# A change to a kernel

A Trainium2 kernel in Tile for eight cores. Each change is traced through the code before it is run; then its result is given, and at the end why.

## The inputs

From the reference program:

~~~python
kernel_name = 'mk_adaln_d1_jaxref_r8_361d2b'
~~~

The reference program's inputs, by name, type and shape, before any split over the cores:

~~~text
L0_attn_x: bfloat16 [2, 1024, 256]
L0_attn_wq: bfloat16 [256, 2048]
L0_attn_bq: bfloat16 [2048]
L0_attn_wkv: bfloat16 [256, 1024]
L0_attn_bkv: bfloat16 [1024]
L0_attn_wo: bfloat16 [2048, 256]
L0_ffn_gate_w: bfloat16 [8, 256]
L0_ffn_expert_w: bfloat16 [8, 256, 256]
L0_ffn_expert_b: bfloat16 [8, 256]
L0_c: bfloat16 [2, 256]
L0_wmod: bfloat16 [256, 1536]
~~~

## The kernel

This version passes the check below. Parts that the changes do not touch are left out, as marked.

~~~python
import ml_dtypes
import numpy as np
import concourse.bass as bass
from concourse import mybir
BF = mybir.dt.bfloat16
F32 = mybir.dt.float32
ALU = mybir.AluOpType
ACT = mybir.ActivationFunctionType
T = 1024
E = 256
D = 128
NH = 4
SCALE = float(1.0 / np.sqrt(128.0))
EPS = 1e-5
RL_MIN = 1e-30
RL_MAX = 1e30
def input_shard_spec():
    grp = ("core_b", "hbm")
    return {
        "L0_attn_x": ("core_a", None, None),
        "L0_attn_wq": (None, grp),
        "L0_attn_bq": (grp,),
        "L0_attn_wkv": (None, grp),
        "L0_attn_bkv": (grp,),
        "L0_attn_wo": (grp, None),
        "L0_ffn_expert_w": (("core_a", "core_b", "hbm"), None, None),
    }
def _bf(a):
    return np.ascontiguousarray(a, dtype=np.float32).astype(ml_dtypes.bfloat16)
def _pe_t():
    pos = np.arange(T, dtype=np.float32)[:, None]
    i = np.arange(0, D, 2, dtype=np.float32)
    inv_freq = np.exp(-(np.log(np.float32(10000.0)) * i / np.float32(D))).astype(np.float32)
    ang = pos * inv_freq
    pe = np.zeros((T, D), dtype=np.float32)
    pe[:, 0::2] = np.sin(ang)
    pe[:, 1::2] = np.cos(ang)
    return _bf(pe.T)
def _sel():
    s = np.zeros((5, 128, 128), dtype=np.float32)
    for q in range(128):
        s[4, q, (q % 8) * 16 + q // 8] = 1.0
    for t in range(4):
        for k in range(128):
            b, i = k // 64, k % 16
            s[t, k, b * 64 + t * 16 + i] = 1.0
    return _bf(s.transpose(1, 0, 2))
def kernel(tc, ins, outs):
# ... lines 49 to 58 left out
    with (
        tc.sbuf_pool(name="const", bufs=1) as cp,
        tc.sbuf_pool(name="work", bufs=2) as wp,
        tc.sbuf_pool(name="pp", bufs=14) as pp,
        tc.psum_pool(name="psS", bufs=3) as psS,
        tc.psum_pool(name="psO", bufs=1) as psO,
        tc.psum_pool(name="psM", bufs=2) as psM,
    ):
        V, S, P, G = nc.vector, nc.scalar, nc.tensor, nc.gpsimd
        x_sb = cp.tile([128, 8, E], BF, name="x_sb")
        x_res = cp.tile([128, 8, E], BF, name="x_res")
        c3 = cp.tile([3, E], BF, name="c3")
        wmod_sb = cp.tile([128, 2, 6 * E], BF, name="wmod_sb")
        wkv_sb = cp.tile([128, 2, 256], BF, name="wkv_sb")
        wq_sb = cp.tile([128, 2, 512], BF, name="wq_sb")
        peT = cp.tile([128, T], BF, name="peT")
        b6 = cp.tile([6, D], BF, name="b6")
        ew_sb = cp.tile([128, 2, E], BF, name="ew_sb")
        wo_sb = cp.tile([128, NH, E], BF, name="wo_sb")
        gw_sb = cp.tile([128, E], BF, name="gw_sb")
        eb_sb = cp.tile([128, E], BF, name="eb_sb")
        wbz = [cp.tile([128, 128], BF, name=f"wbz{p}") for p in range(2)]
        sel = cp.tile([128, 5, 128], BF, name="sel")
        ident = cp.tile([128, 128], BF, name="ident")
        ones_bf = cp.tile([128, 128], BF, name="ones_bf")
        eps_t = cp.tile([128, 1], F32, name="eps_t")
        warm = cp.tile([128, 512], BF, name="warm")
        s6 = cp.tile([128, 2, 8], BF, name="s6")
        sg = cp.tile([128, 2, 4], F32, name="sg")
        modT = cp.tile([128, 16, 4], F32, name="modT")
        ca1 = cp.tile([128, 2], F32, name="ca1")
        gT = cp.tile([128, 2, 2, 4], F32, name="gT")
        gc1 = cp.tile([128, 2, 2, 4], F32, name="gc1")
        gc2 = cp.tile([128, 2, 2, 4], F32, name="gc2")
        hT = [cp.tile([128, T], BF, name=f"hT{k}") for k in range(2)]
        mv = cp.tile([128, 8, 2], F32, name="mv")
        rstd = cp.tile([128, 8], F32, name="rstd")
        xn = cp.tile([128, 8, E], BF, name="xn")
        bT = cp.tile([128, 8], F32, name="bT")
        KT = cp.tile([128, T], BF, name="KT")
        QT = cp.tile([128, NH, T], BF, name="QT")
        rla = cp.tile([128, 8, NH], F32, name="rla")
        Va = cp.tile([128, 8, 130], BF, name="Va")
        wo_ga = cp.tile([128, NH, E], BF, name="wo_ga")
        gaR = cp.tile([128, E], BF, name="gaR")
        gwT = cp.tile([128, 2, 8], BF, name="gwT")
        bmask = cp.tile([128, 2], F32, name="bmask")
        sb2 = cp.tile([128, 2, 128], BF, name="sb2")
        sbe = cp.tile([2, E], BF, name="sbe")
        sbG = cp.tile([2, 8, E], BF, name="sbG")
        sbr = cp.tile([16, E], BF, name="sbr")
        sgR = cp.tile([128, 8], F32, name="sgR")
        selm = cp.tile([128, 4, 128], BF, name="selm")
        qident = cp.tile([128, 128], BF, name="qident")
        sbW = cp.tile([128, E], BF, name="sbW")
        gbR = cp.tile([128, E], F32, name="gbR")
        cbR = cp.tile([128, E], F32, name="cbR")
        sbR = cp.tile([128, E], F32, name="sbR")
        WeT = cp.tile([128, 8, 2, E], BF, name="WeT")
        ewT = cp.tile([128, 2, E], BF, name="ewT")
        PIECES = ((0, 4, E), (4, 3, E + 2), (7, 1, E + 4))
        pay = [cp.tile([128, n * w], BF, name=f"pay{q}") for q, n, w in PIECES]
        rcv = [cp.tile([128, n * w], BF, name=f"rcv{q}") for q, n, w in PIECES]
        fin = [cp.tile([128, 8, E], BF, name=f"fin{p}") for p in range(2)]
        mine = [cp.tile([128, E], BF, name=f"mine{p}") for p in range(2)]
        rcv_s = [cp.tile([128, 4 * E], BF, name=f"rcv_s{p}") for p in range(2)]
        fin_s = [cp.tile([128, 8, E], BF, name=f"fin_s{p}") for p in range(2)]
        mine_s = [cp.tile([128, E], BF, name=f"mine_s{p}") for p in range(2)]
        xb = x[0, :, :].rearrange("(n p) e -> p n e", p=128)
        wmod_r = wmod[:, :].rearrange("(k p) n -> p k n", p=128)
        with tc.collective(
            replica_groups=[list(range(8))],
            shared_outs=[WeT[:], sbG[:]] + [t[:] for t in rcv + fin + rcv_s + fin_s],
            sems=14,
        ) as cc, tc.manual_schedule():
            def all_gather(dst, src, sem):
                inc = cc.remote_dma_broadcast_einops(dst, src, remote_sem=sem, repeat="R p f -> S p R f")
                cc.wait_inc(sem, inc, acquire=[dst])
            def all_to_all(dst, src, sem):
                inc = cc.remote_dma_broadcast_einops(dst, src, remote_sem=sem, rearrange="R (S i) f -> S (R i) f")
                cc.wait_inc(sem, inc, acquire=[dst])
            S.preload_act_table_set("natural_log_exp_and_others")
            pid = nc.scalar.partition_id()
            nc.sync.dma_start(out=x_sb[:, 0:2, :], in_=xb[:, 0:2, :])
            nc.sync.dma_start(out=c3[1:3, :], in_=c[:, :])
            nc.sync.dma_start(out=x_sb[:, 2:4, :], in_=xb[:, 2:4, :])
            nc.scalar.dma_start(out=c3[0:1, :], in_=c[bass.ds(pid // 4, 1), :])
            nc.sync.dma_start(out=wmod_sb[:, :, 0:512], in_=wmod_r[:, :, 0:512])
            nc.sync.dma_start(out=wkv_sb[:], in_=wkv[:, :].rearrange("(k p) n -> p k n", p=128))
            nc.sync.dma_start(out=x_sb[:, 4:8, :], in_=xb[:, 4:8, :])
            nc.sync.dma_start(out=wq_sb[:], in_=wq[:, :].rearrange("(k p) n -> p k n", p=128))
            nc.sync.dma_start(out=peT[:, 0:512], in_=pe_d[:, 0:512])
            nc.sync.dma_start(out=wmod_sb[:, :, 512:768], in_=wmod_r[:, :, 512:768])
            nc.sync.dma_start(out=wo_sb[:], in_=wo[:, :].rearrange("(h p) n -> p h n", p=128))
            nc.sync.dma_start(out=peT[:, 512:1024], in_=pe_d[:, 512:1024])
            nc.sync.dma_start(out=sel[:], in_=sel_d[:])
            nc.sync.dma_start(out=ew_sb[:], in_=ew[0, :, :].rearrange("(k p) d -> p k d", p=128))
            nc.sync.dma_start(out=wmod_sb[:, :, 768:1536], in_=wmod_r[:, :, 768:1536])
            for n in range(8):
                nc.sync.dma_start(
                    out=x_res[:, n, :], in_=x[0, n * 128 : (n + 1) * 128, :].rearrange("(i s) e -> s i e", s=8)
                )
            G.memset(ones_bf[:], 1.0)
            G.memset(eps_t[:], EPS)
            G.affine_select(
                out=ident[:], in_=ones_bf[:], pattern=[[1, 128]], compare_op=ALU.is_equal, fill=0.0, base=0,
                channel_multiplier=-1,
            )
            nc.gpsimd.dma_start(out=b6[0:4, :], in_=bq[:].rearrange("(h p) -> h p", p=128))
            nc.gpsimd.dma_start(out=b6[4:6, :], in_=bkv[:].rearrange("(o p) -> o p", o=2))
            G.memset(Va[:, :, 128:130], 1.0)
            G.memset(bmask[:], 0.0)
            G.memset(bmask[0:64, 0:1], 1.0)
            G.memset(bmask[64:128, 1:2], 1.0)
            def warm_up(n, pool=psM, tag="m"):
                pw = pool.tile([128, 512], F32, tag=tag, name="ps_warm")
                for _ in range(n):
                    P.matmul(pw[:], lhsT=warm[:, 0:128], rhs=warm[:], start=True, stop=True)
            def mod_matmuls(lo, hi, pool=psM, tag="m"):
                psm = pool.tile([128, 512], F32, tag=tag, name="ps_mod")
                for ch in range(lo, hi):
                    for k in range(2):
                        P.matmul(
                            psm[:, (ch - lo) * 8 : (ch - lo) * 8 + 6],
                            lhsT=wmod_sb[:, k, ch * 128 : (ch + 1) * 128],
                            rhs=s6[:, k, 0:6],
                            start=(k == 0),
                            stop=(k == 1),
                        )
                v = psm[:, 0 : (hi - lo) * 8].rearrange("p (n c) -> p n c", c=8)
                hi_t = cp.tile([128, 8, 4], F32, name=f"modhi{lo}")
                V.tensor_copy(hi_t[:, 0 : hi - lo, 0:3], v[:, :, 0:3])
                return v, hi_t
            def mod_finish(lo, hi, v, hi_t):
                V.tensor_tensor(modT[:, lo:hi, 0:3], hi_t[:, 0 : hi - lo, 0:3], v[:, :, 3:6], ALU.add)
            reps = {}
            def rep_of(name, src, own=False):
                reps[name] = []
                for k in range(2):
                    t = cp.tile([128, 128], BF, name=f"rep_{name}{k}")
                    if own:
                        G.tensor_copy(t[:], src[:, k, 0:1].broadcast_to([128, 128]))
                    else:
                        G.tensor_copy(
                            t[:].rearrange("p (b m) -> p b m", b=2),
                            src[:, k, 1:3].unsqueeze(2).broadcast_to([128, 2, 64]),
                        )
                    reps[name].append(t)
            def row_of(name):
                psr = psM.tile([128, 512], F32, tag="m", name="ps_row")
                for k in range(2):
                    P.matmul(
                        psr[:, k * 128 : (k + 1) * 128], lhsT=reps[name][k][:], rhs=ident[:], start=True, stop=True
                    )
                return psr[:, 0:E]
            def stats(ns):
                sts = []
                for n in ns:
                    st = wp.tile([128, 6], F32, tag="st", bufs=4, name="st")
                    V.bn_stats(st[:], x_sb[:, n, :])
                    sts.append(st)
                for n, st in zip(ns, sts):
                    V.bn_aggr(mv[:, n, :], st[:])
            def rstd_of(dst, var):
                t1 = wp.tile([128, 8], F32, tag="lnv", name="lnv")
                n = dst.shape[1]
                S.activation(t1[:, 0:n], var, ACT.Ln, bias=eps_t[:])
                S.activation(dst, t1[:, 0:n], ACT.Exp, scale=-0.5)
            def normalise(n, eng=V):
                eng.tensor_scalar(
                    xn[:, n, :], x_sb[:, n, :], mv[:, n, 0:1], rstd[:, n : n + 1], ALU.subtract, ALU.mult
                )
            pst = {}
            def ln_transposes(n, w, pool=psM, tags=("m", "m")):
                if n % w == 0:
                    for k in range(2):
                        pst[k] = pool.tile([128, w * 128], BF, tag=tags[k], name=f"ps_t{k}")
                c = (n % w) * 128
                for k in range(2):
                    P.transpose(pst[k][:, c : c + 128], xn[:, n, k * 128 : (k + 1) * 128], ident[:])
            def hT_evac(cs, both=False):
                V.tensor_scalar(hT[0][:, cs], pst[0][:], ca1[:, 0:1], modT[:, 0, 0:1], ALU.mult, ALU.add)
                if both:
                    V.tensor_scalar(hT[1][:, cs], pst[1][:], ca1[:, 1:2], modT[:, 1, 0:1], ALU.mult, ALU.add)
                else:
                    S.activation(hT[1][:, cs], pst[1][:], ACT.Identity, bias=modT[:, 1, 0:1], scale=ca1[:, 1:2])
            def proj(cs, w, dst, bias, eng, pool, tag):
                n = cs.stop - cs.start
                ps = pool.tile([128, 512], F32, tag=tag, name="ps_qk")
                for k in range(2):
                    P.matmul(
                        ps[:, 0:n], lhsT=w[:, k, :], rhs=hT[k][:, cs], start=(k == 0), stop=(k == 1 and eng != "act")
                    )
                if eng == "dve":
                    V.scalar_tensor_tensor(dst, ps[:, 0:n], bias, peT[:, cs], ALU.add, ALU.add)
                elif eng == "act":
                    P.matmul(ps[:, 0:n], lhsT=ident[:], rhs=peT[:, cs], start=False, stop=True)
                    S.activation(dst, ps[:, 0:n], ACT.Identity, bias=bias)
                else:
                    t = wp.tile([128, 512], BF, tag="qb", bufs=3, name="qb")
                    S.activation(t[:], ps[:], ACT.Identity, bias=bias)
                    V.tensor_tensor(dst, t[:], peT[:, cs], ALU.add)
            def k_proj(cs, eng, pool=psM, tag="m"):
                proj(cs, wkv_sb[:, :, 0:128], KT[:, cs], bT[:, 4:5], eng, pool, tag)
            def q_proj(cs, h, eng, pool=psS, tag="S"):
                proj(cs, wq_sb[:, :, h * 128 : (h + 1) * 128], QT[:, h, cs], bT[:, h : h + 1], eng, pool, tag)
            def v_proj(n0, n1, eng, pool=psM, tag="m"):
                psv = pool.tile([128, n1 - n0, 128], F32, tag=tag, name="ps_v")
                for n in range(n0, n1):
                    for k in range(2):
                        P.matmul(
                            psv[:, n - n0, :], lhsT=hT[k][:, n * 128 : (n + 1) * 128], rhs=wkv_sb[:, k, 128:256],
                            start=(k == 0), stop=(k == 1),
                        )
                if eng == "dve":
                    V.tensor_copy(Va[:, n0:n1, 0:128], psv[:])
                else:
                    S.copy(Va[:, n0:n1, 0:128], psv[:])
            pts = {}
            acc_o = {}
            LAST_BANK = ((0, 0), (0, 1), (1, 0), (0, 2))
            def s_unit(qt, kb):
                pss = psS.tile([128, 512], F32, tag="S", name="ps_s")
                P.matmul(
                    pss[:], lhsT=KT[:, kb * 128 : (kb + 1) * 128], rhs=QT[:, :, qt * 128 : (qt + 1) * 128],
                    start=True, stop=True,
                )
                pt = pp.tile([128, 512], BF, tag="P", name="pt")
# ... lines 287 to 294 left out
            def pv_unit(qt, kb, first, last):
                if first:
                    acc_o[0] = psO.tile([128, 512], F32, tag="oA", name="ps_oA")
                    acc_o[1] = psO.tile([128, 512], F32, tag="oB", name="ps_oB")
                pt = pts.pop((qt, kb))
                for h in range(NH):
                    i, c = LAST_BANK[h] if qt == 7 else (h // 2, h % 2)
                    P.matmul(
                        acc_o[i][:, c * 129 : c * 129 + 129],
                        lhsT=pt[:, h * 128 : (h + 1) * 128],
                        rhs=Va[:, kb, 0:129],
                        start=(first and c == 0),
                        stop=last,
                        skip_group_check=True,
                    )
            at_of, aT_of = {}, {}
            def o_evac(qt):
                at, rls, ovs = [], [], []
                for i in range(2):
                    ov = acc_o[i][:, 0:258].rearrange("p (h c) -> p h c", h=2)
                    rl = rla[:, qt, 2 * i : 2 * i + 2]
                    V.reciprocal(rl, ov[:, :, 128])
                    rls.append(rl)
                    ovs.append(ov)
                for i in range(2):
                    t = wp.tile([128, 2, 128], BF, tag=f"at{i}", name="at")
# ... lines 321 to 329 left out
            def o_transposes(qt):
                at = at_of.pop(qt)
                aT = [wp.tile([128, 2, 128], BF, tag=f"aT{i}", bufs=4, name="aT") for i in range(2)]
                psa = psM.tile([128, NH, 128], BF, tag="m", name="ps_at")
                for h in range(NH):
                    P.transpose(psa[:, h, :], at[h // 2][:, h % 2, :], sel[:, 4, :])
                for i in range(2):
                    V.tensor_scalar(aT[i][:], psa[:, 2 * i : 2 * i + 2, :], bT[:, 5:6], None, ALU.add)
                aT_of[qt] = aT
            def last_evac():
# ... lines 340 to 343 left out
                at01 = cp.tile([128, 2, 128], BF, name="at01")
                at2 = cp.tile([128, 128], BF, name="at2")
                at3 = cp.tile([128, 128], BF, name="at3")
# ... lines 347 to 352 left out
            def last_transposes(at01, at2, at3):
                aT01 = cp.tile([128, 2, 128], BF, name="aT01")
                aT2 = cp.tile([128, 128], BF, name="aT2")
                aT3 = cp.tile([128, 128], BF, name="aT3")
                pa = psM.tile([128, 2, 128], BF, tag="m", name="ps_a01")
                pb = psS.tile([128, 128], BF, tag="S", name="ps_a2")
                pc = psM.tile([128, 128], BF, tag="m", name="ps_a3")
# ... lines 360 to 367 left out
            def last_proj(aT):
                hf = E // 2
                ps = [psO.tile([128, 512], F32, tag="oAoB"[2 * i : 2 * i + 2], name="ps_lp") for i in range(2)]
                P.matmul(ps[1][:, 0:hf], lhsT=qident[:], rhs=x_res[:, 7, hf:E], start=True, stop=False)
                for i in (1, 0):
                    for h in range(NH):
                        P.matmul(
                            ps[i][:, 0:hf], lhsT=aT[h], rhs=wo_ga[:, h, i * hf : (i + 1) * hf],
                            start=(h == 0 and i == 0), stop=(h == NH - 1),
                        )
                V.scalar_tensor_tensor(
                    pay[2][:, 0:hf], x_res[:, 7, 0:hf], 0.25, ps[0][:, 0:hf], ALU.mult, ALU.add,
                    accum_out=pay[2][:, E : E + 1],
                )
                with nc.allow_low_precision(reason="the row sums travel as bf16, like the rows"):
                    S.activation(
                        pay[2][:, hf:E], ps[1][:, 0:hf], ACT.Identity, accum_out=pay[2][:, E + 1 : E + 2]
                    )
            def out_proj(qt):
# ... lines 387 to 390 left out
                psp = psM.tile([128, 512], F32, tag="m", name="ps_p")
# ... lines 392 to 400 left out
            WOVEN, SLOW = range(2)
            def moe(p, mode, src, mine, fin, sems):
                ps1 = psM.tile([128, 512], F32, tag="m", name="ps_x1")
# ... lines 404 to 406 left out
                st = wp.tile([128, 6], F32, tag="st", bufs=4, name="st2")
                V.bn_stats(st[:], ps1[:, 0:E])
                mv2 = wp.tile([128, 2], F32, tag="mv2", name="mv2")
                V.bn_aggr(mv2[:], st[:])
                yield
                rs2 = wp.tile([128, 1], F32, tag="rs2", name="rs2")
                rstd_of(rs2[:], mv2[:, 1:2])
                xc = wp.tile([128, E], F32, tag="xc", name="xc")
                V.scalar_tensor_tensor(xc[:], ps1[:, 0:E], mv2[:, 0:1], cbR[:], ALU.subtract, ALU.mult)
                yield
                x1 = wp.tile([128, E], BF, tag="x1", name="x1")
                S.copy(x1[:], ps1[:, 0:E])
                h2 = wp.tile([128, E], BF, tag="h2", name="h2")
# ... lines 420 to 422 left out
                if mode == WOVEN:
                    pst2 = psM.tile([128, 2, 128], BF, tag="m", name="ps_h2")
                    for k in range(2):
                        P.transpose(pst2[:, k, :], h2[:, k * 128 : (k + 1) * 128], ident[:])
                    t = wp.tile([128, 2, 128], BF, tag="h2Tw", name="h2Tw")
                    V.tensor_copy(t[:], pst2[:])
                    h2T = [t[:, 0, :], t[:, 1, :]]
                else:
                    for k in range(2):
                        pst2 = psM.tile([128, 128], BF, tag="m", name="ps_h2")
                        P.transpose(pst2[:], h2[:, k * 128 : (k + 1) * 128], ident[:])
                        t = wp.tile([128, 128], BF, tag=f"h2T{k}", name=f"h2T{k}")
# ... lines 435 to 440 left out
                psg = psM.tile([128, 512], F32, tag="m", name="ps_g")
                for k in range(2):
                    P.matmul(psg[:, 0:8], lhsT=h2T[k], rhs=gwT[:, k, :], start=(k == 0), stop=(k == 1))
                def y_mm(j):
                    if mode == WOVEN and j % 2 == 0:
                        psy = psO.tile([128, 512], F32, tag="acc", name="ps_y")
                    elif mode == WOVEN:
                        psy = psM.tile([128, 512], F32, tag="m", name="ps_y")
                    else:
                        psy = psS.tile([128, 512], F32, tag="S", name="ps_y")
# ... lines 451 to 459 left out
                lg_t = wp.tile([128, 8], F32, tag="lg", name="lg")
                V.tensor_copy(lg_t[:], psg[:, 0:8])
                lg = lg_t[:]
                mx = wp.tile([128, 8], F32, tag="mx", name="mx")
                V.max(mx[:], lg)
                nm = wp.tile([128, 1], F32, tag="nm", name="nm")
                V.tensor_scalar(nm[:], mx[:, 0:1], -1.0, None, ALU.mult)
                ee = wp.tile([128, 8], F32, tag="ee", name="ee")
                S.activation(ee[:], lg, ACT.Exp, bias=nm[:])
                yield
                ww = wp.tile([128, 8], F32, tag="ww", name="ww")
                sm = wp.tile([128, 1], F32, tag="sm", name="sm")
                V.scalar_tensor_tensor(ww[:], lg, mx[:, 1:2], ee[:], ALU.is_ge, ALU.mult, accum_out=sm[:])
                (V if mode == WOVEN else G).tensor_copy(wbz[0][:, 0:8], ww[:])
                psw = psM.tile([128, 128], BF, tag="m", name="ps_w")
                wT = wp.tile([128, 128], BF, tag="wT", name="wT")
                t1 = wp.tile([128, E], BF, tag="t1", name="t1")
                acc = wp.tile([128, E], F32, tag="acc", name="acc")
                def y_add(j):
                    for i in range(2):
                        e = 2 * j + i
                        y = psy[j][:, i * E : (i + 1) * E]
                        if e == 0:
                            V.tensor_scalar(acc[:], y, ww[:, 0:1], None, ALU.mult)
                        else:
                            V.scalar_tensor_tensor(acc[:], y, ww[:, e : e + 1], acc[:], ALU.mult, ALU.add)
# ... lines 486 to 495 left out
                if mode == WOVEN:
                    psy[3] = psS.tile([128, 512], F32, tag="S", name="ps_y")
# ... lines 498 to 503 left out
                    y7 = cp.tile([128, E], BF, name="y7")
# ... lines 505 to 508 left out
                    psb = psS.tile([128, 512], F32, tag="S", name="ps_acc")
                else:
# ... lines 511 to 513 left out
                    psb = psM.tile([128, 512], F32, tag="m", name="ps_acc")
                P.matmul(psb[:, 0:E], lhsT=wT[:], rhs=eb_sb[:], start=True, stop=(mode != WOVEN))
                if mode == WOVEN:
                    P.matmul(psb[:, 0:E], lhsT=ident[:], rhs=y7[:], start=False, stop=True)
                V.scalar_tensor_tensor(acc[:], psb[:, 0:E], 1.0, acc[:], ALU.mult, ALU.add)
                V.scalar_tensor_tensor(t1[:], acc[:], sm[:], gbR[:], ALU.mult, ALU.mult)
                yield
                V.tensor_tensor(mine[p][:], t1[:], x1[:], ALU.add)
                all_gather(fin[p][:], mine[p][:], sems[0])
            def fill(n):
                if n:
                    pw = psO.tile([128, 512], F32, tag="acc", name="ps_fill")
                for _ in range(n):
                    P.matmul(pw[:, 0:E], lhsT=ident[:], rhs=warm[:, 0:E], start=True, stop=True)
            def moe_last(src):
                ps1 = [psM.tile([128, 512], F32, tag="m", name=f"ps_x{i}") for i in range(2)]
                def x1_mm(t):
                    for c in (E, E + 1):
                        P.matmul(
                            ps1[0][:, E : E + 1], lhsT=selm[:, t, :], rhs=src[t][:, c : c + 1],
                            start=(t == 0 and c == E), stop=(t == 3 and c > E), skip_group_check=True,
                        )
                    for i in range(2):
                        P.matmul(
                            ps1[i][:, 0:E], lhsT=sel[:, t, :], rhs=src[t][:, 0:E], start=(t == 0 and i == 1),
                            stop=(t == 3), skip_group_check=True,
                        )
                for t in range(3):
# ... lines 542 to 544 left out
                mean = cp.tile([128, 1], F32, name="mean")
                V.tensor_copy(mean[:], ps1[0][:, E : E + 1])
                xc = wp.tile([128, E], BF, tag="h2", name="xcb")
                V.scalar_tensor_tensor(xc[:], ps1[0][:, 0:E], ps1[0][:, E : E + 1], cbR[:], ALU.subtract, ALU.mult)
                junk = cp.tile([128, E], BF, name="junk")
                ssq = cp.tile([128, 1], F32, name="ssq")
                S.activation(junk[:], ps1[1][:, 0:E], ACT.Square, bias=mean[:], scale=-1.0, accum_out=ssq[:])
                lnv = cp.tile([128, 1], F32, name="lnv2")
                rs = cp.tile([128, 1], F32, name="rs")
                std = cp.tile([128, 1], F32, name="std")
# ... lines 555 to 557 left out
                bstd = cp.tile([128, 2], BF, name="bstd")
# ... lines 559 to 561 left out
                pst2 = psS.tile([128, 2, 128], BF, tag="S", name="ps_h2")
                for k in range(2):
                    P.transpose(pst2[:, k, :], xc[:, k * 128 : (k + 1) * 128], ident[:])
                xT = cp.tile([128, 2, 128], BF, name="xT")
                V.tensor_copy(xT[:], pst2[:])
                fill(FILL[4])
                psg = psS.tile([128, 512], F32, tag="S", name="ps_g")
                for k in range(2):
                    P.matmul(psg[:, 0:8], lhsT=xT[:, k, :], rhs=gwT[:, k, :], start=(k == 0), stop=(k == 1))
                psw = psM.tile([128, 128], BF, tag="m", name="ps_w")
                yp = []
                for j, (pool, tag) in enumerate(((psS, "S"), (psO, "oA"), (psO, "oB"), (psS, "S"), (psM, "m"))):
                    yp.append(pool.tile([128, 512], F32, tag=tag, name="ps_y"))
                def y(e):
                    return yp[e // 2][:, (e % 2) * E : (e % 2) * E + E] if e < 6 else yp[e - 3][:, 0:E]
                def y_mm(j):
                    es = slice(2 * j, 2 * j + 2) if j < 3 else slice(j + 3, j + 4)
                    n = (es.stop - es.start) * E
                    for k in range(2):
                        P.matmul(
                            yp[j][:, 0:n], lhsT=xT[:, k, :], rhs=WeT[:, es, k, :], start=(k == 0), stop=(k == 1)
                        )
                for j in range(4):
                    y_mm(j)
                x1 = cp.tile([128, E], BF, name="x1b")
                S.copy(x1[:], ps1[1][:, 0:E])
                rsv = cp.tile([128, 1], F32, name="rsv")
                V.tensor_copy(rsv[:], rs[:])
                lg_t = wp.tile([128, 8], F32, tag="lg", name="lg")
                V.scalar_tensor_tensor(lg_t[:], psg[:, 0:8], rsv[:], sgR[:], ALU.mult, ALU.add)
                lg = lg_t[:]
                mx = wp.tile([128, 8], F32, tag="mx", name="mx")
                V.max(mx[:], lg)
                dl = cp.tile([128, 8], F32, name="dl")
                V.tensor_scalar(dl[:], lg, mx[:, 0:1], None, ALU.subtract)
                ee = wp.tile([128, 8], F32, tag="ee", name="ee")
                S.activation(ee[:], dl[:], ACT.Exp)
                ys = cp.tile([128, 8, E], BF, name="ys")
                dg = cp.tile([128, 2, 128], BF, name="dg")
                V.tensor_copy(ys[:, 0, :], y(0))
                S.copy(ys[:, 2, :], y(2))
                ww = wp.tile([128, 8], F32, tag="ww", name="ww")
                sm = wp.tile([128, 1], F32, tag="sm", name="sm")
                V.scalar_tensor_tensor(ww[:], lg, mx[:, 1:2], ee[:], ALU.is_ge, ALU.mult, accum_out=sm[:])
                G.tensor_tensor(
                    wbz[1][:, 0:16].rearrange("p (b e) -> p b e", b=2), ww[:].unsqueeze(1).broadcast_to([128, 2, 8]),
                    bstd[:].unsqueeze(2).broadcast_to([128, 2, 8]), ALU.mult,
                )
                P.transpose(psw[:], wbz[1][:], ident[:])
                y_mm(4)
                wT = cp.tile([128, 128], BF, name="wT2")
                for i in range(2):
                    V.tensor_scalar(dg[:, i, :], ident[:], ww[:, 2 * i : 2 * i + 1], None, ALU.mult)
                ysum = cp.tile([128, E], F32, name="ysum")
                V.reciprocal(sm[:], sm[:])
                V.tensor_scalar(ysum[:], y(1), ww[:, 1:2], None, ALU.mult)
                for e in (3, 4, 5, 7):
                    S.mul(ys[:, e, :], y(e), ww[:, e : e + 1])
                V.tensor_copy(wT[:], psw[:])
                V.scalar_tensor_tensor(ys[:, 6, :], y(6), ww[:, 6:7], ysum[:], ALU.mult, ALU.add)
                gs = cp.tile([128, E], F32, name="gs")
                V.tensor_scalar(gs[:], gbR[:], sm[:], rs[:], ALU.mult, ALU.mult)
                psb = psO.tile([128, 512], F32, tag="acc", name="ps_acc")
                order = (0, 2, 3, 8, 4, 5, 6, 7)
                for n, e in enumerate(order):
                    P.matmul(
                        psb[:, 0:E],
                        lhsT=wT[:] if e == 8 else dg[:, e // 2, :] if e in (0, 2) else ident[:],
                        rhs=sbW[:] if e == 8 else ys[:, e, :],
                        start=(n == 0), stop=(n == 7),
                    )
                t1 = cp.tile([128, E], BF, name="t1b")
                V.tensor_tensor(t1[:], psb[:, 0:E], gs[:], ALU.mult)
                V.tensor_tensor(mine[1][:], t1[:], x1[:], ALU.add)
                sems = cc.sems[5:7] + cc.sems[11:13]
                for q in range(4):
                    rows = slice(q * 32, q * 32 + 32)
                    all_gather(fin[1][rows, :, :], mine[1][rows, :], sems[q])
                for q in range(4):
                    rows = slice(q * 32, q * 32 + 32)
                    t0 = 512 + (q % 2) * 256
                    ov = out[q // 2, t0 : t0 + 256, :].rearrange("(m r) e -> m (r e)", r=8)
                    (nc.sync, nc.scalar)[q % 2].dma_start(out=ov, in_=fin[1][rows, :, :].rearrange("p r e -> p (r e)"))
            def store(p, fin, eng):
                ov = out[:, p * 512 : (p + 1) * 512, :].rearrange("b (m r) e -> b m (r e)", r=8)
                eng.dma_start(out=ov, in_=fin[p][:].rearrange("p r e -> p (r e)"))
            def slow_path():
                pay_s = cp.tile([128, 8 * E], BF, name="pay_s")
                maskw = cp.tile([128, 2 * T], F32, name="maskw")
                G.memset(maskw[:], 3.0e38)
                G.affine_select(
                    out=maskw[:], in_=maskw[:], pattern=[[-1, 2 * T]], compare_op=ALU.is_ge, fill=-3.0e38,
                    base=T - 128, channel_multiplier=1,
                )
                with tc.For_i(0, 8, 1) as qt:
                    aTs = [wp.tile([128, 128], BF, tag=f"aTs{h}", name="aTs") for h in range(NH)]
                    for h in range(NH):
                        sm_t = wp.tile([128, T], F32, tag="sm_t", name="sm_t")
                        for i in range(2):
                            pss = psS.tile([128, 512], F32, tag="S", name="ps_ss")
                            P.matmul(
                                pss[:], lhsT=QT[:, h, bass.ds(qt * 128, 128)], rhs=KT[:, i * 512 : (i + 1) * 512],
                                start=True, stop=True,
                            )
                            V.scalar_tensor_tensor(
                                sm_t[:, i * 512 : (i + 1) * 512], pss[:], SCALE,
                                maskw[:, bass.ds((7 - qt) * 128 + i * 512, 512)], ALU.mult, ALU.min,
                            )
                        nmx = wp.tile([128, 1], F32, tag="nmx", name="nmx")
                        V.tensor_reduce(nmx[:], sm_t[:], mybir.AxisListType.X, ALU.max, negate=True)
                        pb = wp.tile([128, T], BF, tag="pb", name="pb")
                        ls = wp.tile([128, 1], F32, tag="ls", name="ls")
                        S.activation(pb[:], sm_t[:], ACT.Exp, bias=nmx[:], accum_out=ls[:])
                        psp_t = psM.tile([128, 8, 128], BF, tag="m", name="ps_pt")
                        for kb in range(8):
                            P.transpose(psp_t[:, kb, :], pb[:, kb * 128 : (kb + 1) * 128], ident[:])
                        pT = wp.tile([128, 8, 128], BF, tag="pT", name="pT")
                        V.tensor_copy(pT[:], psp_t[:])
                        pso_s = psM.tile([128, 512], F32, tag="m", name="ps_os")
                        for kb in range(8):
                            P.matmul(
                                pso_s[:, 0:128], lhsT=pT[:, kb, :], rhs=Va[:, kb, 0:128], start=(kb == 0), stop=(kb == 7)
                            )
                        V.reciprocal(ls[:], ls[:])
                        at_s = wp.tile([128, 128], BF, tag="at_s", name="at_s")
                        V.tensor_scalar(at_s[:], pso_s[:, 0:128], ls[:], None, ALU.mult)
                        psa_s = psM.tile([128, 128], BF, tag="m", name="ps_as")
                        P.transpose(psa_s[:], at_s[:], sel[:, 4, :])
                        V.tensor_scalar(aTs[h][:], psa_s[:], bT[:, 5:6], None, ALU.add)
                    psp = psM.tile([128, 512], F32, tag="m", name="ps_ps")
                    for h in range(NH):
                        P.matmul(psp[:, 0:E], lhsT=aTs[h][:], rhs=wo_ga[:, h, :], start=(h == 0), stop=(h == NH - 1))
                    V.scalar_tensor_tensor(
                        pay_s[:, bass.ds(qt * E, E)], x_res[:, bass.ds(qt, 1), :].rearrange("p o e -> p (o e)"), 0.25,
                        psp[:, 0:E], ALU.mult, ALU.add,
                    )
                for p in range(2):
                    all_to_all(rcv_s[p][:], pay_s[:, p * 4 * E : (p + 1) * 4 * E], cc.sems[7 + p])
                for p in range(2):
                    src = [rcv_s[p][:, t * E : (t + 1) * E] for t in range(4)]
                    for _ in moe(p, SLOW, src, mine_s, fin_s, cc.sems[9 + p : 10 + p]):
                        pass
                    store(p, fin_s, nc.sync)
            V.memset(warm[:], 0.0)
            warm_up(6)
            psc = psM.tile([128, 512], BF, tag="m", name="ps_c")
            for k in range(2):
                P.transpose(psc[:, k * 4 : k * 4 + 3], c3[:, k * 128 : (k + 1) * 128], ident[0:3, 0:3])
            cv = psc[:, 0:8].rearrange("p (k c) -> p k c", k=2)[:, :, 0:3]
            warm_up(3, psS, "S")
            stats((0, 1))
            lnv0 = wp.tile([128, 8], F32, tag="lnv", name="lnv")
            S.activation(lnv0[:, 0:2], mv[:, 0:2, 1], ACT.Ln, bias=eps_t[:])
            S.activation(sg[:, :, 0:3], cv, ACT.Exp, scale=-1.0)
            S.activation(rstd[:, 0:2], lnv0[:, 0:2], ACT.Exp, scale=-0.5)
            sts = []
            for n in (2, 3):
                st = wp.tile([128, 6], F32, tag="st", bufs=4, name="st")
                V.bn_stats(st[:], x_sb[:, n, :])
                sts.append(st)
            V.tensor_scalar(sg[:, :, 0:3], sg[:, :, 0:3], 1.0, None, ALU.add)
            V.bn_aggr(mv[:, 2, :], sts[0][:])
            V.bn_aggr(mv[:, 3, :], sts[1][:])
            rstd_of(rstd[:, 2:4], mv[:, 2:4, 1])
            V.reciprocal(sg[:, :, 0:3], sg[:, :, 0:3])
            V.tensor_tensor(s6[:, :, 0:3], sg[:, :, 0:3], cv, ALU.mult)
            V.tensor_tensor(sg[:, :, 0:3], sg[:, :, 0:3], cv, ALU.mult)
            V.tensor_tensor(s6[:, :, 3:6], sg[:, :, 0:3], s6[:, :, 0:3], ALU.subtract)
            normalise(2, G)
            normalise(3, G)
            normalise(0)
            normalise(1)
            psm = psO.tile([128, 512], F32, tag="acc", name="ps_mod0")
            mods = [(j, ch, k) for j in range(2) for ch in range(4) for k in range(2)]
            for n, (j, ch, k) in enumerate(mods):
                P.matmul(
                    psm[:, ch * 4 : ch * 4 + 3], lhsT=wmod_sb[:, k, ch * 128 : (ch + 1) * 128],
                    rhs=s6[:, k, j * 3 : j * 3 + 3], start=(n == 0), stop=(j == 1 and k == 1),
                    skip_group_check=True,
                )
            pmv = psm[:, 0:16].rearrange("p (n c) -> p n c", c=4)
            V.tensor_scalar(ca1[:], pmv[:, 2:4, 0], 1.0, None, ALU.add)
            V.tensor_copy(modT[:, 0:2, 0:3], pmv[:, 0:2, 0:3])
            ln_transposes(0, 2)
            ln_transposes(1, 2)
            qa, qb = slice(0, 256), slice(256, 512)
            hT_evac(qa)
            psc2 = psO.tile([128, 512], BF, tag="acc", name="ps_c2")
            P.transpose(psc2[:, 0:6], b6[:, :], ident[0:6, 0:6])
            V.tensor_copy(bT[:, 0:6], psc2[:, 0:6])
            stats((4,))
            q_proj(qa, 0, "dve")
            q_proj(qa, 1, "dve")
            k_proj(qa, "act")
            q_proj(qa, 2, "dve")
            q_proj(qa, 3, "act", psM, "m")
            ln_transposes(2, 2, psO, ("oA", "oB"))
            ln_transposes(3, 2, psO, ("oA", "oB"))
            hT_evac(qb)
            stats((5, 6, 7))
            hh = slice(512, 1024)
            def second_half():
                gsrc = modT[:, 4:16, :].rearrange("p (a b) c -> p a b c", a=2)[:, :, 0:2, 0:3]
                rstd_of(rstd[:, 4:8], mv[:, 4:8, 1])
                q_proj(qb, 0, "dve", psO, "acc")
                k_proj(qb, "act")
                v_proj(0, 2, "dve")
                normalise(4)
                normalise(5)
                yield
                q_proj(qb, 1, "act")
                q_proj(qb, 2, "dve")
                q_proj(qb, 3, "act", psM, "m")
                normalise(6)
                normalise(7)
                yield
                v, hi_t = mod_matmuls(4, 12, psO, "acc")
                for n in range(4, 8):
                    ln_transposes(n, 4)
                v_proj(2, 4, "act", psS, "S")
                mod_finish(4, 12, v, hi_t)
                hT_evac(hh, both=True)
                yield
                V.tensor_scalar(gc1[:, :, :, 0:3], gsrc, 0.0, 2.0, ALU.is_ge, ALU.mult)
                yield
                k_proj(hh, "dve")
                V.tensor_scalar(gc1[:, :, :, 0:3], gc1[:, :, :, 0:3], -1.0, None, ALU.add)
                yield
                q_proj(hh, 1, "dve")
                V.tensor_tensor(gc2[:, :, :, 0:3], gc1[:, :, :, 0:3], gsrc, ALU.mult)
                V.scalar_tensor_tensor(
                    gT[:, :, :, 0:3], gc2[:, :, :, 0:3], 0.25, gc1[:, :, :, 0:3], ALU.max, ALU.mult
                )
                rep_of("ga", gT[:, 0], own=True)
                G.memset(gw_sb[:], 0.0)
                G.memset(eb_sb[:], 0.0)
                nc.sync.dma_start(out=gw_sb[0:8, :], in_=gate_w[:, :])
                for i in range(2):
                    nc.sync.dma_start(out=eb_sb[8 * i : 8 * i + 8, :], in_=eb[:, :])
                yield
                q_proj(hh, 0, "dve", psM, "m")
                rep_of("sb", modT[:, 6:8, :])
                G.memset(sb2[:], 0.0)
                yield
                q_proj(hh, 3, "both")
                q_proj(hh, 2, "dve")
                S.copy(gaR[:], row_of("ga"))
                yield
                v_proj(4, 8, "act")
                V.tensor_tensor(wo_ga[:], wo_sb[:], gaR[:].unsqueeze(1).broadcast_to([128, NH, E]), ALU.mult)
                rep_of("cb", modT[:, 8:10, :])
                rep_of("gb", gT[:, 1])
                G.tensor_copy(sb2[:, :, 0:2], modT[:, 6:8, 1:3])
                yield
            def middle():
                psw = psM.tile([128, 2, E], BF, tag="m", name="ps_we")
# ... lines 818 to 829 left out
                pse = psO.tile([128, 512], F32, tag="acc", name="ps_sbe")
# ... lines 831 to 834 left out
                for b in range(2):
                    nc.sync.dma_start(out=sbr[8 * b : 8 * b + 8, :], in_=sbG[b : b + 1, :, :])
                yield
                S.activation(cbR[:], row_of("cb"), ACT.Identity, bias=1.0)
# ... lines 839 to 847 left out
                psg = psM.tile([128, 1024], BF, tag="m", name="ps_gw")
# ... lines 849 to 855 left out
                pss = psM.tile([128, 512], F32, tag="m", name="ps_sg")
# ... lines 857 to 864 left out
            LAG = 3
            NS = len(s_list)
            O_STEP = {0: 11, 1: 12, 2: 13, 3: 14, 4: 24, 5: 31, 6: 35}
# ... lines 868 to 876 left out
            while i < len(seq) - 2:
                kind, idx = seq[i]
                if kind == "P" and idx > 0 and p_list[idx][0] != p_list[idx - 1][0] and seq[i + 1][0] == "S":
                    seq[i], seq[i + 1] = seq[i + 1], seq[i]
                    i += 1
# ... lines 882 to 891 left out
            for kind, idx in seq:
# ... lines 893 to 906 left out
                if not first:
                    pv_unit(qt, kb, False, kb == qt)
                if kb == qt and qt < 7:
                    if first:
                        pv_unit(qt, kb, True, True)
                        first = False
                    o_evac(qt)
# ... lines 914 to 928 left out
                if first:
                    pv_unit(qt, kb, True, kb == qt)
            assert not events
            FILL = (1, 1, 0, 3, 1)
# ... lines 933 to 938 left out
            okc = cp.tile([128, 8 * NH], F32, name="okc")
            okb = cp.tile([128, 1], BF, name="okb")
# ... lines 941 to 948 left out
            pso = psS.tile([128, 512], F32, tag="S", name="ps_ok")
            P.matmul(pso[:, 0:1], lhsT=ones_bf[:], rhs=okb[:], start=True, stop=True)
            V.tensor_scalar(
                pay[2][:, E + 2 : E + 4], pso[:, 0:1].broadcast_to([128, 2]), float(128 * 8 * NH), None, ALU.is_equal
# ... lines 953 to 961 left out
            for _ in moe0:
                pass
            store(0, fin, nc.sync)
            for _ in last:
                pass
            bad_t = cp.tile([1, 1], mybir.dt.int32, name="bad")
            psf = psM.tile([128, 512], F32, tag="m", name="ps_flag")
            P.matmul(psf[0:1, 0:1], lhsT=rcv[2][:, E + 2 : E + 3], rhs=ones_bf[:, 0:1], start=True, stop=True)
            V.tensor_scalar(bad_t[:], psf[0:1, 0:1], 128.0, None, ALU.not_equal)
            bad = nc.values_load(bad_t[0:1, 0:1], min_val=0, max_val=1)
# ... lines 972 to 974 left out
~~~

## The check

Each version is built for the chip and then run in the instruction-level simulator with its race detector on. The run must end, and the outputs must be finite and agree with the reference within bounds. A version can fail by a data race, a semaphore race, a deadlock, NaN or inf, wrong values, a read of memory that it has not written, or a refusal by the build. The simulator fills memory that was never written with NaN and refuses most reads of bytes that still belong to an earlier tile. Tile gives a tile its slot at its first write; tiles of one tag take their slots in the order in which the code first writes them, while other ready work may be reordered; a deadlock over slots is found when the kernel is built.

## Change 1, to the kernel above

~~~diff
--- before.py
+++ after.py
@@ -145,9 +145,9 @@
             nc.scalar.dma_start(out=c3[0:1, :], in_=c[bass.ds(pid // 4, 1), :])
             nc.sync.dma_start(out=wmod_sb[:, :, 0:512], in_=wmod_r[:, :, 0:512])
             nc.sync.dma_start(out=wkv_sb[:], in_=wkv[:, :].rearrange("(k p) n -> p k n", p=128))
-            nc.sync.dma_start(out=x_sb[:, 4:8, :], in_=xb[:, 4:8, :])
             nc.sync.dma_start(out=wq_sb[:], in_=wq[:, :].rearrange("(k p) n -> p k n", p=128))
             nc.sync.dma_start(out=peT[:, 0:512], in_=pe_d[:, 0:512])
+            nc.sync.dma_start(out=x_sb[:, 4:8, :], in_=xb[:, 4:8, :])
             nc.sync.dma_start(out=wmod_sb[:, :, 512:768], in_=wmod_r[:, :, 512:768])
             nc.sync.dma_start(out=wo_sb[:], in_=wo[:, :].rearrange("(h p) n -> p h n", p=128))
             nc.sync.dma_start(out=peT[:, 512:1024], in_=pe_d[:, 512:1024])
@@ -634,13 +634,15 @@
                 V.tensor_tensor(t1[:], psb[:, 0:E], gs[:], ALU.mult)
                 V.tensor_tensor(mine[1][:], t1[:], x1[:], ALU.add)
                 sems = cc.sems[5:7] + cc.sems[11:13]
+                cuts = (0, 40, 64, 96, 128)
                 for q in range(4):
-                    rows = slice(q * 32, q * 32 + 32)
+                    rows = slice(cuts[q], cuts[q + 1])
                     all_gather(fin[1][rows, :, :], mine[1][rows, :], sems[q])
                 for q in range(4):
-                    rows = slice(q * 32, q * 32 + 32)
-                    t0 = 512 + (q % 2) * 256
-                    ov = out[q // 2, t0 : t0 + 256, :].rearrange("(m r) e -> m (r e)", r=8)
+                    rows = slice(cuts[q], cuts[q + 1])
+                    b, m0 = rows.start // 64, rows.start % 64
+                    t0, t1 = 512 + 8 * m0, 512 + 8 * (rows.stop - 64 * b)
+                    ov = out[b, t0:t1, :].rearrange("(m r) e -> m (r e)", r=8)
                     (nc.sync, nc.scalar)[q % 2].dma_start(out=ov, in_=fin[1][rows, :, :].rearrange("p r e -> p (r e)"))
             def store(p, fin, eng):
                 ov = out[:, p * 512 : (p + 1) * 512, :].rearrange("b (m r) e -> b m (r e)", r=8)
@@ -704,11 +706,11 @@
                     store(p, fin_s, nc.sync)
             V.memset(warm[:], 0.0)
             warm_up(6)
-            psc = psM.tile([128, 512], BF, tag="m", name="ps_c")
+            psc = psS.tile([128, 512], BF, tag="S", name="ps_c")
             for k in range(2):
                 P.transpose(psc[:, k * 4 : k * 4 + 3], c3[:, k * 128 : (k + 1) * 128], ident[0:3, 0:3])
             cv = psc[:, 0:8].rearrange("p (k c) -> p k c", k=2)[:, :, 0:3]
-            warm_up(3, psS, "S")
+            warm_up(2, psS, "S")
             stats((0, 1))
             lnv0 = wp.tile([128, 8], F32, tag="lnv", name="lnv")
             S.activation(lnv0[:, 0:2], mv[:, 0:2, 1], ACT.Ln, bias=eps_t[:])
@@ -725,19 +727,17 @@
             rstd_of(rstd[:, 2:4], mv[:, 2:4, 1])
             V.reciprocal(sg[:, :, 0:3], sg[:, :, 0:3])
             V.tensor_tensor(s6[:, :, 0:3], sg[:, :, 0:3], cv, ALU.mult)
-            V.tensor_tensor(sg[:, :, 0:3], sg[:, :, 0:3], cv, ALU.mult)
-            V.tensor_tensor(s6[:, :, 3:6], sg[:, :, 0:3], s6[:, :, 0:3], ALU.subtract)
             normalise(2, G)
             normalise(3, G)
             normalise(0)
             normalise(1)
+            V.tensor_tensor(sg[:, :, 0:3], sg[:, :, 0:3], cv, ALU.mult)
             psm = psO.tile([128, 512], F32, tag="acc", name="ps_mod0")
-            mods = [(j, ch, k) for j in range(2) for ch in range(4) for k in range(2)]
-            for n, (j, ch, k) in enumerate(mods):
+            mods = [(ch, k) for ch in range(4) for k in range(2)]
+            for n, (ch, k) in enumerate(mods):
                 P.matmul(
                     psm[:, ch * 4 : ch * 4 + 3], lhsT=wmod_sb[:, k, ch * 128 : (ch + 1) * 128],
-                    rhs=s6[:, k, j * 3 : j * 3 + 3], start=(n == 0), stop=(j == 1 and k == 1),
-                    skip_group_check=True,
+                    rhs=s6[:, k, 0:3], start=(n == 0), stop=(k == 1), skip_group_check=True,
                 )
             pmv = psm[:, 0:16].rearrange("p (n c) -> p n c", c=4)
             V.tensor_scalar(ca1[:], pmv[:, 2:4, 0], 1.0, None, ALU.add)
@@ -749,7 +749,7 @@
             psc2 = psO.tile([128, 512], BF, tag="acc", name="ps_c2")
             P.transpose(psc2[:, 0:6], b6[:, :], ident[0:6, 0:6])
             V.tensor_copy(bT[:, 0:6], psc2[:, 0:6])
-            stats((4,))
+            V.tensor_tensor(s6[:, :, 3:6], sg[:, :, 0:3], s6[:, :, 0:3], ALU.subtract)
             q_proj(qa, 0, "dve")
             q_proj(qa, 1, "dve")
             k_proj(qa, "act")
@@ -758,7 +758,7 @@
             ln_transposes(2, 2, psO, ("oA", "oB"))
             ln_transposes(3, 2, psO, ("oA", "oB"))
             hT_evac(qb)
-            stats((5, 6, 7))
+            stats((4, 5, 6, 7))
             hh = slice(512, 1024)
             def second_half():
                 gsrc = modT[:, 4:16, :].rearrange("p (a b) c -> p a b c", a=2)[:, :, 0:2, 0:3]
~~~

### Trace

1. The hunks, in order.
 - Load queue: the `nc.sync.dma_start` of `x_sb[:, 4:8, :]` moves behind `wq_sb` and `peT[:, 0:512]`.
 - Tail of `moe_last`: the four gathers and stores are cut at rows 0, 40, 64, 96, 128 instead of every 32. This touches `fin[1]`, `mine[1]`, four semaphores, `out`, and the names `t1` and `b`.
 - `psc`: from pool psM tag "m" to psS tag "S"; the following warm-up drops from 3 matmuls to 2.
 - `sg`/`s6`: the fp32 product moves behind four normalisations, and the low half `s6[:, :, 3:6]` moves behind the `bT` copy.
 - First modulation matmuls: the `j` loop goes, leaving 8 matmuls on `s6[:, k, 0:3]` instead of 16.
 - `stats((4,))` is merged into `stats((4, 5, 6, 7))`.

2. Load move. Does any reader of `x_sb[:, 4:8, :]` come before the load? The first is `V.bn_stats(st[:], x_sb[:, n, :])` with n = 4, now in `stats((4, 5, 6, 7))` after `hT_evac(qb)`. The load is still issued in the block above all compute, and its destination overlaps neither `wq_sb` nor `peT`. The Trainium skill (DMA page) states that completion on one queue is not FIFO, so queue position gives no order; the reader's tracked dependency on the tile's write supplies the wait.

3. Row cuts, run by hand for all four trips.
 - q=0: rows 0:40, b=0, m0=0, t0=512, t1=512+8*40=832; 320 tokens, a view [40, 2048].
 - q=1: rows 40:64, b=40//64=0, m0=40, t0=832, t1=512+8*64=1024; 192 tokens, [24, 2048].
 - q=2: rows 64:96, b=1, m0=0, t0=512, t1=512+8*(96-64)=768; [32, 2048].
 - q=3: rows 96:128, b=1, m0=32, t0=768, t1=1024; [32, 2048].
 The source `fin[1][rows, :, :].rearrange("p r e -> p (r e)")` has 40, 24, 32 and 32 partitions of 8*256 = 2048, matching each time. The output ranges tile 512:1024 of both batches with no overlap and no gap. No piece crosses partition 64, where the batch changes.

4. Does rebinding `t1` destroy something still needed? The tile `t1` is last read in `V.tensor_tensor(mine[1][:], t1[:], x1[:], ALU.add)`, before the loops. The rebinding to an integer happens afterwards, and the printed remainder of the function does not use the tile again. `b` also becomes local to `moe_last`; no printed earlier line in that function reads a `b`. Lines 542 to 544 and 555 to 561 are left out.

5. Can 40 and 24 rows upset the gathers? `inc = cc.remote_dma_broadcast_einops(...)` returns the increment and `cc.wait_inc(sem, inc, acquire=[dst])` waits for exactly that amount, so no hard-coded count is tied to 32 rows. Each piece has its own semaphore from `cc.sems[5:7] + cc.sems[11:13]`, four entries, unchanged. Within a piece, source and destination both have the same number of rows, and the pieces are disjoint. The DMA page's engine split depends on the outer dimension, and 40 or 24 gives a valid split. Starting at partition 40 concerns only DMAs here, no compute engine. The Trainium skill does not say whether the remote broadcast has a rule about row counts; that remains a residual risk.

6. Slots of tag "S" (3 banks). First writes are now: `psc` in slot 0, the warm-up tile in slot 1, `q_proj(qa, 0)` in slot 2, and `q_proj(qa, 1)` needs a slot back. The last reader of `cv` is the moved `V.tensor_tensor(sg[:, :, 0:3], sg[:, :, 0:3], cv, ALU.mult)`, written before `psm` and well before `q_proj(qa, 1)`. Does that reader need any PE work queued behind the reuse? It needs `sg` and `cv` only, and nothing written ahead of it on VectorE needs such work, so no cycle forms. Tag "m": the warm-up is followed by two `ps_t` tiles, the second reusing the warm-up's bank, which no engine reads. `psc` is [128, 512] bf16, 1024 bytes, within a bank.

7. The transposes write `psc` columns 0..2 and 4..6; the PSUM page says an odd count of 2-byte elements also zeroes the half-word after the last. Those are columns 3 and 7, and `cv` takes only `0:3` of each four.

8. `sg`/`s6` order on VectorE. `s6[:, :, 0:3]` = sigmoid times `cv` comes first, reading the old `sg`; then `sg` is overwritten by the fp32 product; then `s6[:, :, 3:6]` takes the difference. The data order is the same as before. Who reads the low half before it is written? The new first matmuls read only `s6[:, k, 0:3]`; `mod_matmuls(4, 12, ...)`, in `second_half`, reads `0:6` and is written after the new low-half line. The write is complete under a tracked dependency. The normalisations do not touch `sg`, `s6` or `psc`.

9. PSUM group of `psm`. n=0 is (ch 0, k 0) with start, which clears the bank's bits and writes columns 0:3. n=1 (0, 1) adds. n=2 (1, 0) has no start, finds columns 4:7 clear and overwrites; n=3 adds. At n=6 and n=7, columns 12:15 behave likewise. No second start occurs, so no partial sum is lost. Readers take `pmv[:, 2:4, 0]` and `pmv[:, 0:2, 0:3]`, all written. The stop flag per chunk does not alter the sums: the PSUM page says `last_mm` has no effect.

10. Does losing the low half spoil values? Only chunks 0 to 3 (attention shift and scale) now use the bf16 rounding of silu(c), relative error at most about 2^-8 per term, averaged over 256 terms. `wmod_sb`, `hT`, `KT` and `QT` are bf16 already, so this is the same size as existing roundings. The gate signs, tested by `ALU.is_ge` on `modT[:, 4:16]`, still come from high plus low halves. Expert selection can be nudged only near ties. The bound is not printed, so a small risk stays.

11. Merged statistics. Tag "st" has 4 buffers: tiles for n=0,1 and n=2,3 use slots 0..3, and all four are aggregated before. The call for 4..7 first writes four tiles into slots 0..3, then aggregates; exactly four are live, so the fifth is never requested. `mv[:, 4:8, 1]` is read by `rstd_of(rstd[:, 4:8], ...)` in `second_half`, afterwards.

12. Weighing. No printed line yields a race, an unwritten read or a slot cycle. The riskiest new access is the gather of rows 0:40 and 40:64, closed by `cc.wait_inc(sem, inc, acquire=[dst])` with the returned increment and by the matching store slices. Remaining doubt lies in a builder rule on row counts and in the lowered precision of step 10. The forecast is a pass.

Verdict before the run: it passes the check (chance of passing: 82 in 100).

### Result

The version passed the check.

## Why change 1 passed

A near version deadlocked:

~~~text
concourse.bass_interp.DeadlockException: Deadlock detected!
Tile ps_t1_273 (needed by I-275, InstMatmult from kernel.py::238) is waiting for a slot of tag 'm' of pool 'psM' (bufs=2); all of that tag's slots are held by ps_c_229, ps_t0_272.
If the tiles on a line above must be live at the same time, raise bufs= for their tag or give some of them another tag.
Core 0, ins I-276, InstMatmult from kernel.py::238 deadlocked waiting for instruction I-275, InstMatmult from kernel.py::238 to start in instruction I-276
Core 0, ins I-277, InstMatmult from kernel.py::238 deadlocked waiting for instruction I-276, InstMatmult from kernel.py::238 to start in instruction I-277
[cut]
~~~

From that version to this one:

~~~diff
--- before.py
+++ after.py
@@ -707,5 +707,5 @@
             V.memset(warm[:], 0.0)
             warm_up(6)
-            psc = psM.tile([128, 512], BF, tag="m", name="ps_c")
+            psc = psS.tile([128, 512], BF, tag="S", name="ps_c")
             for k in range(2):
                 P.transpose(psc[:, k * 4 : k * 4 + 3], c3[:, k * 128 : (k + 1) * 128], ident[0:3, 0:3])
@@ -732,4 +732,5 @@
             normalise(0)
             normalise(1)
+            V.tensor_tensor(sg[:, :, 0:3], sg[:, :, 0:3], cv, ALU.mult)
             psm = psO.tile([128, 512], F32, tag="acc", name="ps_mod0")
             mods = [(ch, k) for ch in range(4) for k in range(2)]
@@ -749,5 +750,4 @@
             P.transpose(psc2[:, 0:6], b6[:, :], ident[0:6, 0:6])
             V.tensor_copy(bT[:, 0:6], psc2[:, 0:6])
-            V.tensor_tensor(sg[:, :, 0:3], sg[:, :, 0:3], cv, ALU.mult)
             V.tensor_tensor(s6[:, :, 3:6], sg[:, :, 0:3], s6[:, :, 0:3], ALU.subtract)
             q_proj(qa, 0, "dve")
~~~

The place most likely to break was the bank held by `psc`. Its last reader is the second multiply by `cv`, and VectorE runs in written order under `tc.manual_schedule()`. In the near version that multiply stood after `hT_evac(qa)` and the `bT` copy, and `psc` used tag "m" with bufs=2. `ln_transposes(0, 2)` needs two "m" tiles. The message shows `ps_t1_273` waiting while `ps_c_229` and `ps_t0_272` hold both slots. `ps_c_229` is released only after the multiply, which VectorE reaches only after its own line of `hT_evac(qa)`. That line reads all of `pst[0]` (`ps_t0_272`), whose second transpose is queued on TensorE behind the waiting first write of `ps_t1_273`, so the cycle closes; `pst[1]` is read by ScalarE.

The passing version puts the multiply before `psm`, ahead of `hT_evac(qa)`, and also moves `psc` to tag "S" with three slots. There `psc`, the warm-up and `q_proj(qa, 0)` take the slots, and `q_proj(qa, 1)` needs one back after the multiply is already ahead on VectorE. Either measure alone appears sufficient by the code; no run of either alone is shown. The kernel before the change kept `psc` in "m" safely because its multiplies preceded `hT_evac(qa)`. The rule fits the message and the pool's bufs: a tile holds its slot until its last access, for `psc` its last reader.

The trace in hindsight. The forecast was right. Step 6 decided it: `psc` leaves tag "m", and its last reader is written before `psm`, so no slot cycle forms. Step 5 is false where it says `cc.wait_inc` "waits for exactly that amount": by default it executes nothing, and later accesses of `dst` on this core wait for the count. The stores read `fin[1][rows, :, :]`, so they do wait. The row spans of step 3 (40, 24, 32, 32) and the 8 matmuls of step 9 recount correctly. Step 4 set aside left-out lines of `moe_last`; it is slightly off in counting 555 to 561 as left out, since line 558, which makes `bstd`, is printed. The pass settles for the checker the doubts on broadcast row counts and on lowered precision; it settles nothing about the chip.

To carry over. When a change delays the last reader of a PSUM tile past work on the same engine that needs later tiles of its tag, count the tag's slots and check that the reader is not queued behind work that depends on the write waiting for the slot, or on anything queued behind that write.
